# A change to a kernel

A Trainium2 kernel in raw Bass. Each change is traced through the code before it is run; then its result is given, and at the end why.

## The inputs

From the reference program:

~~~python
kernel_name = 'mk_vit_tower_cls_d2_tok_img1024_r4_761f64'
~~~

The reference program's inputs, by name, type and shape:

~~~text
x: float32 [16, 3, 96, 96]
cls_tok: float32 [1, 1, 256]
L0_tok_Wp: float32 [768, 256]
L0_tok_bp: float32 [256]
L0_tok_ln1_g: float32 [768]
L0_tok_ln1_b: float32 [768]
L0_tok_ln2_g: float32 [256]
L0_tok_ln2_b: float32 [256]
L0_attn_Wq: float32 [256, 256]
L0_attn_bq: float32 [256]
L0_attn_Wk: float32 [256, 256]
L0_attn_bk: float32 [256]
L0_attn_Wv: float32 [256, 256]
L0_attn_bv: float32 [256]
L0_attn_Wo: float32 [256, 256]
L0_attn_bo: float32 [256]
L0_ffn_centroids: float32 [8, 256]
L0_ffn_ln_g: float32 [8, 256]
L0_ffn_ln_b: float32 [8, 256]
L0_ffn_w1: float32 [8, 1024, 256]
L0_ffn_b1: float32 [8, 1024]
L0_ffn_w2: float32 [8, 256, 1024]
L0_ffn_b2: float32 [8, 256]
L1_attn_w_q: float32 [256, 256]
L1_attn_w_k: float32 [256, 256]
L1_attn_w_v: float32 [256, 256]
L1_attn_w_o: float32 [256, 256]
L1_ffn_router_w: float32 [256, 8]
L1_ffn_router_b: float32 [8]
L1_ffn_w1: float32 [8, 256, 2048]
L1_ffn_w2: float32 [8, 1024, 256]
~~~

## The kernel

This version passes the check below. Parts that the changes do not touch are left out, as marked.

~~~python
from contextlib import ExitStack
import numpy as np
import concourse.bass as bass
from concourse import mybir
P = 128
IMAGES, CHANNELS, SIDE, PATCH = 16, 3, 96, 16
GRID = SIDE // PATCH
SEQ = GRID * GRID + 1
TOKENS = IMAGES * SEQ
TILES = -(-TOKENS // P)
ROWS = TILES * P
D = 256
DC = D // P
PD = PATCH * PATCH * CHANNELS
PC = PD // P
HEADS, HD = 16, 16
PAIRS = IMAGES // 2
PW = 2 * SEQ
HALF = TOKENS // 2
QPAD = 64
EXPERTS, FF = 8, 1024
FC = FF // P
# ... lines 23 to 26 left out
STATIC = EXPERTS - 2
WIN = P
SPILLS = (TOKENS - 1) // WIN
LAST_BLOCK = STATIC + 1 + SPILLS
DUMP = (LAST_BLOCK + 1) * WIN
SLOTS = DUMP + 2 * P
EPS = 1e-5
SCALE = HD ** -0.5
NEG = -1e30
WARM_MATMULS = 16
HALF_EVEN = 12582912.0
# ... lines 38 to 40 left out
ALU = mybir.AluOpType
ACT = mybir.ActivationFunctionType
AX = mybir.AxisListType
def constant_columns():
# ... lines 45 to 57 left out
    tables = {
# ... lines 59 to 62 left out
        "causal": np.tile(causal, (1, 8)),
# ... lines 64 to 70 left out
        "ones": np.ones((P, P)),
        "first": np.broadcast_to(EXPERTS - np.arange(EXPERTS), (P, EXPERTS)),
        "full": np.broadcast_to(WIN * np.arange(1, 1 + SPILLS), (P, SPILLS)),
        "own_window": np.broadcast_to(WIN * own_block, (P, EXPERTS)),
# ... lines 75 to 91 left out
CONST, CONST_ROWS, CONST_AT = constant_columns()
CONST_FIRST = P + TILES
def vit_tower(nc, xp, cls_ln2b, Wp, ln1, bp, ln2_g, const, const_rows, wa0, ba0, wo0, bo0, cent, w1_0, w2_0, par_0, b2_0,
              wa1, router, router_b, w1_1, w2_1, out):
    with ExitStack() as ctx:
        def sb(name, shape, dt=F32):
            return ctx.enter_context(nc.sbuf_tensor(name, shape, dt))
        def sem(name):
            return ctx.enter_context(nc.semaphore(name))
        slots_in = nc.dram_tensor("slots_in", [SLOTS, D], F32)
        slots_out = nc.dram_tensor("slots_out", [SLOTS, D], F32)
        slot_row = nc.dram_tensor("slot_row", [P, TILES], F32)
        cst = sb("cst", [P, CONST.shape[1]])
        def table(name, rows=P):
            a, b = CONST_AT[name]
            return cst[0:rows, a:b]
# ... lines 108 to 211 left out
        psum = ctx.enter_context(nc.psum_tensor("psum", [P, 8, 512], F32))
        block = None
        S = {}
        def s(name):
            if name not in S:
                S[name] = sem(name)
            return S[name]
        class Chain:
            def __init__(self, eng, name):
                self.eng, self.sem, self.n, self.base = eng, s(name), 0, 0
            def __call__(self, ins):
                ins.then_inc(self.sem, 1)
                self.n += 1
                self.eng.wait_ge(self.sem, self.base + self.n)
            def post(self, ins):
                ins.then_inc(self.sem, 1)
                self.n += 1
                return self.n
            def until(self, ticket):
                self.eng.wait_ge(self.sem, ticket)
            def loop(self, index, per):
                self.start, self.per = self.n, per
                self.base = index * per
            def again(self, offset):
                self.n = self.start + offset
            def end(self, count):
                self.base, self.n = 0, self.start + count
# ... lines 239 to 263 left out
        def zeros_sync(sp):
            sp.wait_ge(s("zeros"), 1)
            for slots in (slots_in, slots_out):
                sp.dma_start(slots[:, :].rearrange("(w p) d -> p w d", p=P),
                             zero[:].rearrange("p (o d) -> p o d", o=1).to_broadcast([P, SLOTS // P, D])).then_inc(s("slots_zeroed"), 16)
        ZEROED = 32
        def norm_vector(dve, do, src, dst, eps_done, prepare=None):
            made, counted = {}, {}
            for i in range(TILES + 2):
                if i < TILES and prepare is not None:
                    made[i] = do.post(prepare(i))
                if 1 <= i <= TILES:
# ... lines 276 to 287 left out
        EMBED_STAGES = [("patch", 0), ("patch", 1), ("patch_norm", 0), ("patch", 2), ("patch_norm", 1), ("patch", 3), ("patch_norm", 2),
                        ("patch", 4), ("patch_norm", 3), ("bias", 0), ("y", 0), ("patch_norm", 4), ("y", 1), ("h", 0), ("y", 2), ("x", 0),
                        ("h", 1), ("y", 3), ("x", 1), ("h", 2), ("y", 4), ("x", 2), ("h", 3), ("h", 4), ("x", 3), ("weights", 0), ("x", 4)]
        POWERS_OF = {"patch": 0, "y": 1, "h": 2}
        NORMS = 3 * TILES
        EMBED_POWERS = [stage for stage in EMBED_STAGES if stage[0] in POWERS_OF]
        def embed_vector(dve, do):
# ... lines 295 to 298 left out
            def centred(i):
                return sc[:, i % 2, 0, 0:D]
            def mean_of(kind, i):
                return mv3[:, POWERS_OF[kind], i, 0:1]
            def rstd_of(kind, i):
                return rstd3[:, POWERS_OF[kind], i:i + 1]
            def statistics(kind, i, src, groups=1):
                width = src.shape[-1] // groups
                for g in range(groups):
                    counted = do.post(nc.vector.bn_stats(stats[:, i, g, :], src[:, g * width:(g + 1) * width]))
                do.until(counted)
                do(nc.vector.bn_aggr(mv3[:, POWERS_OF[kind], i, :], stats[:, i, 0:groups, :]))
                nc.vector.tensor_scalar(veps3[:, POWERS_OF[kind], i:i + 1], mv3[:, POWERS_OF[kind], i, 1:2], EPS, None,
                                        ALU.add).then_inc(s("veps_ready"), 1)
            def power_done(kind, i):
                dve.wait_ge(s("rstd_ready"), EMBED_POWERS.index((kind, i)) + 1)
            for stage, i in EMBED_STAGES:
# ... lines 316 to 322 left out
                elif stage == "bias":
                    dve.wait_ge(s("in_rows"), 48)
                    dve.wait_ge(s("bias_ps"), 1)
                    nc.vector.tensor_tensor(bp_s[:], psum[:, 7, 0:D], bp_s[:], ALU.add).then_inc(s("bias_row"), 1)
                    dve.wait_ge(s("bias_row"), 1)
                elif stage == "weights":
                    weight_means_vector(dve)
                elif stage == "y":
                    dve.wait_ge(s("y_ps"), i + 1)
                    nc.vector.tensor_tensor(x[:, i, :], psum[:, 4 + i % 2, 0:D], bp_s[:], ALU.add).then_inc(s("y_read"), 1)
                    dve.wait_ge(s("y_read"), i + 1)
                    statistics("y", i, x[:, i, :])
                elif stage == "h":
# ... lines 336 to 341 left out
                    dve.wait_ge(s("cls_ps"), i + 1)
                    nc.vector.scalar_tensor_tensor(out=h[:, i, :], in0=centred(i), scalar=rstd_of("y", i), in1=psum[:, 6 + i % 2, 0:D],
                                                   op0=ALU.mult, op1=ALU.add).then_inc(s("h_made"), 1)
                    dve.wait_ge(s("h_made"), i + 1)
# ... lines 346 to 350 left out
        def residual_bias_vector(dve, do):
            dve.wait_ge(s("in_attn0"), 64)
            dve.wait_ge(s("x_normed"), TILES)
            for i in range(TILES):
                last = do.post(nc.vector.tensor_tensor(h[:, i, :], h[:, i, :], bo0_s[:], ALU.add))
            do.until(last)
        def embed_gpsimd(pool):
            pool.wait_ge(s("in_first"), 16)
            for n, (kind, i) in enumerate(EMBED_POWERS):
                k = POWERS_OF[kind]
                pool.wait_ge(s("veps_ready"), n + 1)
                nc.gpsimd.tensor_tensor(rstd3[:, k, i:i + 1], veps3[:, k, i:i + 1], table("minus_half")[:, 0:1],
                                        ALU.pow).then_inc(s("rstd_ready"), 1)
        def two_banks(c):
            b = 2 * (c % 2)
            return psum[:, b:b + 2, :].rearrange("p b n -> p (b n)")[:, 0:ROWS]
        def patch_banks(i):
            b = 2 * (i % 2)
            return psum[:, b:b + 2, :].rearrange("p b n -> p (b n)")[:, 0:PD]
        def tile_bank(i):
            return psum[:, i, 0:D]
        def embed_scalar(act, do):
            act.wait_ge(s("in_embed"), 32)
# ... lines 374 to 385 left out
        def turned_bank(i):
            return i if i < 3 else 10 - i
        def turn_embedded_tensor(pe, i):
            pe.wait_ge(s("x_normed"), i + 1)
            for c in range(DC):
                last = nc.tensor.transpose(bank(turned_bank(i))[:, c * P:(c + 1) * P], x[:, i, c * P:(c + 1) * P], ident)
            last.then_inc(s("turned_ps"), 1)
        def turn_embedded_scalar(act, i):
            act.wait_ge(s("turned_ps"), i + 1)
            nc.scalar.activation(xT[:, :, i * P:(i + 1) * P], bank(turned_bank(i))[:, 0:DC * P].rearrange("p (c n) -> p c n", n=P),
                                 ACT.Copy).then_inc(s("turned"), 1)
        def embed_tensor(pe):
            def turn(i):
                pe.wait_ge(s("patch_normed"), i + 1)
                if i >= 2:
                    pe.wait_ge(s("patchT"), i - 1)
                for c in range(PC):
                    last = nc.tensor.transpose(patch_banks(i)[:, c * P:(c + 1) * P], patches[:, i, c * P:(c + 1) * P], ident)
                last.then_inc(s("patchT_ps"), 1)
            def embed(i):
                pe.wait_ge(s("patchT"), i + 1)
                if i == 0:
                    pe.wait_ge(s("wpg_ready"), PC)
                if i >= 2:
                    pe.wait_ge(s("y_read"), i - 1)
                for c in range(PC):
                    last = nc.tensor.matmul(psum[:, 4 + i % 2, 0:D], patchT[:, c, i * P:(i + 1) * P], wpg_s[:, c, :],
                                            start=(c == 0), stop=(c == PC - 1))
                last.then_inc(s("y_ps"), 1)
            def row_constants(i):
                if i >= 2:
                    pe.wait_ge(s("h_made"), i - 1)
                nc.tensor.matmul(psum[:, 6 + i % 2, 0:D], patch_row[:, i * P:(i + 1) * P], cls_s[:],
                                 start=True, stop=True).then_inc(s("cls_ps"), 1)
            pe.wait_ge(s("zeros"), 1)
            for _ in range(WARM_MATMULS // 2):
                nc.tensor.matmul(psum[:, 7, 0:D], zero[:, 0:P], zero[:], start=True, stop=True)
            pe.wait_ge(s("in_first"), 16)
            turn(0)
            pe.wait_ge(s("in_embed"), 32)
            for c in range(PC):
                last = nc.tensor.matmul(psum[:, 7, 0:D], ln1_s[:, 1, c:c + 1].to_broadcast([P, P]), wp_s[:, c, :], start=(c == 0), stop=(c == PC - 1))
            last.then_inc(s("bias_ps"), 1)
            turn(1)
            embed(0)
            turn(2)
            embed(1)
            turn(3)
            pe.wait_ge(s("in_const"), 32)
            pe.wait_ge(s("in_rows"), 48)
            row_constants(0)
            pe.wait_ge(s("bias_row"), 1)
            row_constants(1)
            embed(2)
            turn(4)
            row_constants(2)
            embed(3)
            row_constants(3)
            embed(4)
            row_constants(4)
            quant_weights_tensor(pe)
            for i in range(3):
                turn_embedded_tensor(pe, i)
        def turn_tensor(pe, src, normed, turned):
            for i in range(TILES):
                pe.wait_ge(s("x_normed"), normed * TILES + i + 1)
                for c in range(DC):
                    last = nc.tensor.transpose(psum[:, i, c * P:(c + 1) * P], src[:, i, c * P:(c + 1) * P], ident)
                last.then_inc(s("turned_ps"), 1)
        def turn_scalar(act, dst, turned):
            for i in range(TILES):
                act.wait_ge(s("turned_ps"), turned * TILES + i + 1)
                nc.scalar.activation(dst[:, :, i * P:(i + 1) * P], psum[:, i, 0:DC * P].rearrange("p (c n) -> p c n", n=P),
                                     ACT.Copy).then_inc(s("turned"), 1)
        swapped = patches[:].rearrange("p t d -> p (t d)")[:, 2 * DC * ROWS:2 * DC * ROWS + 4 * HALF].rearrange("p (s n) -> p s n", n=HALF)
        def bank(b, parts=P):
            return psum[0:parts, b, :]
        def keep_warm(pe, b, count):
            for _ in range(count):
                nc.tensor.matmul(bank(b)[:, 0:8 * SEQ], identb[:], causal_b[:], start=True, stop=True)
        def attention(layer):
            done = layer * PAIRS
            read = layer * (PAIRS + 2) + 2
            L = f"_a{layer}"
            src = xT if layer == 0 else xTb
            weights = wa0_s if layer == 0 else wq1_s
            Q, K, V = 0, 1, 2
            halves = range(2)
            values = [("v", V, c, half) for half in halves for c in range(DC)]
            def queries_keys(half):
                return [("qk", g, c, half) for c in range(DC) for g in (Q, K)]
            by_key = [("t", p) for p in range(PAIRS)]
            if layer == 0:
                units = values[0:2] + queries_keys(0) + by_key[0:4] + values[2:4] + by_key[4:8] + queries_keys(1)
            else:
                units = values + queries_keys(0) + by_key + queries_keys(1)
            banks = 6 if layer == 0 else 8
            def read_count(upto, kind):
                return sum(unit[0] == kind for unit in units[:upto + 1])
            def unit_psum(n, parts=P):
                return psum[0:parts, n % banks, :]
            def project_tensor(pe):
                for n, unit in enumerate(units):
                    if n >= banks:
                        kind = units[n - banks][0]
                        pe.wait_ge(s(f"{kind}_read" + L), read_count(n - banks, kind))
                    if layer == 0 and n == 0:
                        pe.wait_ge(s("turned"), 3)
                    if layer == 0 and n == 4:
                        pe.wait_ge(s("y_read"), TILES)
                    if layer == 0 and n == 5:
                        pe.wait_ge(s("wmean_ready"), 1)
                    if layer == 0 and n == 6:
                        turn_embedded_tensor(pe, 3)
                        turn_embedded_tensor(pe, 4)
                    if layer == 0 and n == 10:
                        pe.wait_ge(s("turned"), TILES)
                    if unit[0] == "t":
                        p = unit[1]
                        pe.wait_ge(s("v_read" + L), DC * (p // (PAIRS // 2) + 1))
                        for j in range(2):
                            for c in range(DC):
                                last = nc.tensor.transpose(
                                    unit_psum(n, PW)[:, j * D + c * P:j * D + (c + 1) * P],
                                    vT[:, c, 2 * p + j, :, :].rearrange("p o k -> p (o k)"), ident)
                    else:
                        _, g, c, half = unit
                        for k in range(DC):
                            last = nc.tensor.matmul(unit_psum(n)[:, 0:HALF], weights[:, k, g, c * P:(c + 1) * P],
                                                    src[:, k, half * HALF:(half + 1) * HALF], start=(k == 0), stop=(k == DC - 1))
                    last.then_inc(s("unit" + L), 1)
            def values_twice(c, half):
                return vT[:, c, half * IMAGES // 2:(half + 1) * IMAGES // 2, :, :]
            def twice(tokens):
                return tokens.rearrange("p (i o k) -> p i o k", o=1, k=SEQ).to_broadcast([P, IMAGES // 2, 2, SEQ])
            turns = [unit for unit in units if unit[0] == "qk"]
            def rotated_part(n):
                _, g, c, half = turns[n]
                return (qr if g == Q else kr)[:, c, half * HALF:(half + 1) * HALF]
            def swap_sync(sp):
                for n in range(len(turns)):
                    sp.wait_ge(s("qk_read" + L), n + 1)
                    if n >= 4:
                        sp.wait_ge(s("rotated"), n - 3)
                    for odd in range(2):
                        sp.dma_start(swapped[odd:P:2, n % 4, :], rotated_part(n)[1 - odd:P:2, :]).then_inc(s(f"swapped{n % 4}"), 16)
            def rotate_vector(dve, half):
                images = lambda a: a.rearrange("p (i k) -> p i k", k=SEQ)
                over_images = lambda name: table(name).rearrange("p (o k) -> p o k", o=1).to_broadcast([P, IMAGES // 2, SEQ])
                for n in range(4 * half, 4 * half + 4):
                    dve.wait_ge(s(f"swapped{n % 4}"), 32 * (n // 4 + 1))
                    nc.vector.tensor_tensor(images(rotated_part(n)), images(rotated_part(n)), over_images("cos"), ALU.mult)
                    nc.vector.tensor_tensor(images(swapped[:, n % 4, :]), images(swapped[:, n % 4, :]), over_images("sin"),
                                            ALU.mult).then_inc(s("products"), 1)
            def project_vector(dve):
                for n, unit in enumerate(units):
                    if unit[0] == "v":
                        _, g, c, half = unit
                        dve.wait_ge(s("unit" + L), n + 1)
                        nc.vector.tensor_tensor(values_twice(c, half), twice(unit_psum(n)[:, 0:HALF]),
                                                twice(invT[:, half * HALF:(half + 1) * HALF]), ALU.mult).then_inc(s("v_read" + L), 1)
                    if unit[0] == "qk":
                        _, g, c, half = unit
                        dve.wait_ge(s("unit" + L), n + 1)
                        nc.vector.tensor_tensor(rotated_part(turns.index(unit)), unit_psum(n)[:, 0:HALF],
                                                invT[:, half * HALF:(half + 1) * HALF], ALU.mult).then_inc(s("qk_read" + L), 1)
            def add_gpsimd(pool, half):
                for n in range(4 * half, 4 * half + 4):
                    pool.wait_ge(s("products"), n + 1)
                    nc.gpsimd.tensor_tensor(rotated_part(n), rotated_part(n), swapped[:, n % 4, :], ALU.add).then_inc(s("rotated"), 1)
            def first_spreads(pool):
                pool.wait_ge(s("rotated") if layer == 0 else s("qk_read" + L), len(turns) // 2)
                spread_gpsimd(pool, 0, 0)
                spread_gpsimd(pool, 1, 1)
            def project_scalar(act):
                for n, unit in enumerate(units):
                    if layer == 0 and n == 6:
                        turn_embedded_scalar(act, 3)
                        turn_embedded_scalar(act, 4)
                    if unit[0] == "v" and layer == 0:
                        _, g, c, half = unit
                        act.wait_ge(s("unit" + L), n + 1)
                        nc.scalar.activation(values_twice(c, half), twice(unit_psum(n)[:, 0:HALF]), ACT.Identity,
                                             bias=ba0_s[:, V, c:c + 1]).then_inc(s("v_read" + L), 1)
                    if unit[0] == "qk" and layer == 0:
                        _, g, c, half = unit
                        act.wait_ge(s("unit" + L), n + 1)
                        nc.scalar.activation(rotated_part(turns.index(unit)), unit_psum(n)[:, 0:HALF], ACT.Identity,
                                             bias=ba0_s[:, g, c:c + 1]).then_inc(s("qk_read" + L), 1)
                    if unit[0] == "t":
                        p = unit[1]
                        act.wait_ge(s("unit" + L), n + 1)
                        nc.scalar.activation(vD[:, 2 * p:2 * p + 2, :], unit_psum(n, PW).rearrange("p (j d) -> p j d", d=D),
                                             ACT.Copy).then_inc(s("t_read" + L), 1)
            def scores_psum(buf):
                return psum[:, 2 * buf:2 * buf + 2, 0:8 * SEQ]
            def scores_tensor(pe, p, buf):
                pe.wait_ge(s("kM_ready"), done + p + 1)
                if not early(p):
                    pe.wait_ge(s("sc_read"), done + p - 1)
                keep_warm(pe, 2 * buf, 2 + 2 * layer)
                for c in range(DC):
                    columns = slice(c * 4 * SEQ, (c + 1) * 4 * SEQ)
                    for j in range(2):
                        rows = slice(64 * j, 64 * j + QPAD)
                        for r in range(2):
                            if layer == 0:
                                block = slice(64 * r, 64 * r + QPAD)
                                nc.tensor.matmul(bank(2 * buf + r)[rows, columns], identb[block, block], causal_b[block, columns],
                                                 start=True, stop=False)
                            last = nc.tensor.matmul(bank(2 * buf + r)[rows, columns], qW[64 * r:64 * r + 64, buf, c, j, :],
                                                    kM[64 * r:64 * r + 64, buf, c, j, :, :].rearrange("p a k -> p (a k)"),
                                                    start=(layer == 1), stop=True)
                last.then_inc(s("sc_ps"), 1)
            def early(p):
                return isinstance(p, int) and p < 2
            def turn_probs_tensor(pe, p, buf):
                pe.wait_ge(s("exp"), done + p + 1)
                if not (isinstance(p, int) and p == 0):
                    pe.wait_ge(s("pT_ready"), done + p)
                for g in range(8):
                    last = nc.tensor.transpose(bank(4 + g // 4, PW)[:, (g % 4) * P:(g % 4 + 1) * P],
                                               prob[:, buf, 2 * g:2 * g + 2, :].rearrange("p a k -> p (a k)"), ident)
                last.then_inc(s("pT_ps"), 1)
            def output_tensor(pe, p, buf):
                pe.wait_ge(s("pT_ready"), done + p + 1)
                pe.wait_ge(s("vM_ready"), done + p + 1)
                dst = bank(6 + buf)
                for g in range(8):
                    r, c, hp = g // 4, (g // 2) % 2, g % 2
                    row = 64 * r + 32 * hp
                    for j in range(2):
                        nc.tensor.matmul(dst[row:row + 32, c * PW + j * SEQ:c * PW + (j + 1) * SEQ],
                                         vM[:, buf, j, c * P + row:c * P + row + 32],
                                         pT[:, buf, g, 64 * j:64 * j + SEQ], start=True, stop=True, tile_position=(0, row))
                    last = nc.tensor.matmul(dst[row:row + 32, (DC + c) * PW:(DC + c + 1) * PW], table("head2", PW)[:, 0:2 * HD],
                                            pT[:, buf, g, :].rearrange("p (j q) -> p j q", j=2)[:, :, 0:SEQ],
                                            start=True, stop=True, tile_position=(0, row))
                last.then_inc(s("o_ps"), 1)
            def tensor(pe):
                pe.wait_ge(s("identb_ready"), 1)
                project_tensor(pe)
                for kind in ("qk", "t", "v"):
                    pe.wait_ge(s(f"{kind}_read" + L), read_count(len(units), kind))
                keep_warm(pe, 6, 8)
                scores_tensor(pe, 0, 0)
                scores_tensor(pe, 1, 1)
                keep_warm(pe, 6, 10)
                turn_probs_tensor(pe, 0, 0)
                with pe.Fori(1, PAIRS // 2) as u:
                    for b in range(2):
                        p = u * 2 + b
                        scores_tensor(pe, p, b)
                        turn_probs_tensor(pe, p - 1, 1 - b)
                        output_tensor(pe, p - 2, b)
                def finish(i):
                    pe.wait_ge(s("o_read"), read + min(PAIRS, -(-(i + 1) * P // PW)))
                    if i == TILES - 1:
                        pe.wait_ge(s("pT_ready"), done + PAIRS)
                    for c in range(DC):
                        if layer == 0:
                            last = nc.tensor.matmul(tile_bank(i), oT[:, c, i * P:(i + 1) * P], wo0_s[:, c, :], start=(c == 0), stop=(c == DC - 1))
                        else:
                            last = nc.tensor.transpose(tile_bank(i)[:, c * P:(c + 1) * P], oT[:, c, i * P:(i + 1) * P], ident)
                    last.then_inc(s("finished" + L), 1)
                pe.wait_ge(s("sc_read"), done + PAIRS - 1)
                finish(0)
                finish(1)
                turn_probs_tensor(pe, PAIRS - 1, 1)
                keep_warm(pe, 3, 6)
                output_tensor(pe, PAIRS - 2, 0)
                finish(2)
                keep_warm(pe, 3, 6)
                output_tensor(pe, PAIRS - 1, 1)
                keep_warm(pe, 5, 12)
                finish(3)
                finish(4)
            def softmax_vector(dve, p, buf):
                heads = lambda a: a.rearrange("p r (n k) -> p r n k", k=SEQ)
                dve.wait_ge(s("sc_ps"), done + p + 1)
                nc.vector.reduce_max(smax[:, buf], heads(scores_psum(buf)), AX.X).then_inc(s("smax"), 1)
                dve.wait_ge(s("smax"), done + p + 1)
                if not early(p):
                    dve.wait_ge(s("exp"), done + p - 1)
                nc.vector.tensor_tensor(heads(sc[:, buf]), heads(scores_psum(buf)),
                                        smax[:, buf].rearrange("p r (n o) -> p r n o", o=1).to_broadcast([P, 2, 8, SEQ]),
                                        ALU.subtract).then_inc(s("sc_read"), 1)
            def output_vector(dve, p, buf):
                dve.wait_ge(s("o_ps"), done + p + 1)
                nc.vector.reciprocal(srec[:], bank(6 + buf)[:, DC * PW:2 * DC * PW]).then_inc(s("srec"), 1)
                dve.wait_ge(s("srec"), done + p + 1)
                dst = oT[:, :, bass.ds(p * PW, PW)]
                raw = bank(6 + buf)[:, 0:DC * PW].rearrange("p (c n) -> p c n", n=PW)
                rec = srec[:].rearrange("p (c n) -> p c n", n=PW)
                if layer == 0:
                    nc.vector.tensor_tensor(dst, raw, rec, ALU.mult).then_inc(s("o_read"), 1)
                else:
                    nc.vector.scalar_tensor_tensor(out=dst, in0=raw, scalar=wmean[:, 2:3], in1=rec, op0=ALU.mult,
                                                   op1=ALU.mult).then_inc(s("o_read"), 1)
                dve.wait_ge(s("o_read"), read + p + 1)
            def vector(dve, do):
                if layer == 0:
                    rotate_vector(dve, 0)
                    residual_bias_vector(dve, do)
                else:
                    project_vector(dve)
                for p in range(2):
# ... lines 693 to 696 left out
                dve.wait_ge(s("o_read"), read)
                with dve.Fori(1, PAIRS // 2) as u:
                    for b in range(2):
                        p = u * 2 + b
                        softmax_vector(dve, p, b)
                        output_vector(dve, p - 2, b)
                output_vector(dve, PAIRS - 2, 0)
                output_vector(dve, PAIRS - 1, 1)
            def spread_gpsimd(pool, p, buf):
                if not early(p):
                    pool.wait_ge(s("sc_ps"), done + p - 1)
                pair = lambda a: a[:, :, bass.ds(p * PW, PW)].rearrange("p c (j k) -> p c j k", k=SEQ)
                nc.gpsimd.tensor_copy(qW[:, buf, :, :, 0:SEQ], pair(qr))
                for c in range(DC):
                    last = nc.gpsimd.tensor_tensor(
                        kM[:, buf, c, :, :, :],
                        kr[:, c, bass.ds(p * PW, PW)].rearrange("p (j o k) -> p j o k", o=1, k=SEQ).to_broadcast([P, 2, 4, SEQ]),
                        table("head4").rearrange("p (o a u) -> p o a u", o=1, u=1).to_broadcast([P, 2, 4, SEQ]), ALU.mult)
                last.then_inc(s("kM_ready"), 1)
            def gpsimd(pool):
                if layer == 0:
                    add_gpsimd(pool, 0)
                first_spreads(pool)
                spread_gpsimd(pool, 2, 0)
                spread_gpsimd(pool, 3, 1)
                if layer == 0:
                    add_gpsimd(pool, 1)
                pool.wait_ge(s("rotated") if layer == 0 else s("qk_read" + L), len(turns))
                with pool.Fori(2, PAIRS // 2) as u:
                    for b in range(2):
                        spread_gpsimd(pool, u * 2 + b, b)
            def mask_values_scalar(act, p, buf):
                act.wait_ge(s("o_read"), read + p - 1)
                of_heads = lambda a, odd: a.rearrange("p j (n a d) -> p (j n) a d", a=2, d=HD)[:, :, odd, :]
                for odd in range(2):
                    last = nc.scalar.activation(of_heads(vM[:, buf], odd), of_heads(vD[:, bass.ds(p * 2, 2), :], odd), ACT.Copy,
                                                scale=table("head2", PW)[:, odd * HD:odd * HD + 1])
                last.then_inc(s("vM_ready"), 1)
            def scalar(act):
                def step(p, buf):
# ... lines 737 to 739 left out
                    nc.scalar.activation(prob[:, buf].rearrange("p n k -> p (n k)"), sc[:, buf].rearrange("p r n -> p (r n)"), ACT.Exp,
                                         scale=SCALE if layer == 0 else qk_scale[:, 0:1]).then_inc(s("exp"), 1)
                    if not (isinstance(p, int) and p == 0):
                        mask_values_scalar(act, p - 1, 1 - buf)
                    act.wait_ge(s("pT_ps"), done + p + 1)
                    if not early(p):
                        act.wait_ge(s("o_ps"), done + p - 1)
                    nc.scalar.activation(pT[:, buf], psum[0:PW, 4:6, :].rearrange("p b (g n) -> p (b g) n", n=P),
                                         ACT.Copy).then_inc(s("pT_ready"), 1)
                project_scalar(act)
                act.wait_ge(s("t_read" + L), PAIRS)
                step(0, 0)
                step(1, 1)
                with act.Fori(1, PAIRS // 2) as u:
                    for b in range(2):
                        step(u * 2 + b, b)
                mask_values_scalar(act, PAIRS - 1, 1)
            return tensor, vector, gpsimd, scalar, swap_sync
        attn0 = attention(0)
        attn1 = attention(1)
        def moe(layer):
            L = f"_m{layer}"
# ... lines 762 to 764 left out
            HC = F1 // P
            SLOT, EARLY, RING = (SLOT0, EARLY0, RING0) if layer == 0 else (SLOT1, EARLY1, RING1)
            LOOPED, EXTRA, LAST = STATIC % RING, EXPERTS % RING, (EXPERTS - 1) % RING
            def w1_slot(slot):
                return arena[:, slot * SLOT:slot * SLOT + DC * F1]
            def w2_slot(slot):
                return arena[:, slot * SLOT + DC * F1:(slot + 1) * SLOT]
            def loads_before(slot):
                return len([e for e in range(EXPERTS) if e % RING == slot])
            def load_count(engine):
                return engine.value_load(winexp_i[0:1, SPILLS + 2:SPILLS + 3], min_val=1, max_val=1 + SPILLS)
            def load_pairs(engine):
                return engine.value_load(winexp_i[0:1, SPILLS + 3:SPILLS + 4], min_val=1, max_val=1 + SPILLS // 2)
            def load_seconds(engine):
                return engine.value_load(winexp_i[0:1, SPILLS + 4:SPILLS + 5], min_val=0, max_val=(1 + SPILLS) // 2)
            def tail_windows(engine, body):
                engine.wait_ge(s("table" + L), 1)
                count, pairs = load_count(engine), load_pairs(engine)
                with engine.Fori(0, pairs) as u:
                    body(u * 2 + STATIC, u, 0)
                    with engine.If(u * 2 + 1 < count):
                        body(u * 2 + STATIC + 1, u, 1)
                return count + STATIC
            def logits_tensor(pe):
                pe.wait_ge(s("in_moe0" if layer == 0 else "in_moe1"), 48 if layer == 0 else 32)
                for i in range(TILES):
                    pe.wait_ge(s("turned"), (1 + layer) * TILES + i + 1)
                    for c in range(DC):
                        last = nc.tensor.matmul(bank(7)[:, i * EXPERTS:(i + 1) * EXPERTS], xT[:, c, i * P:(i + 1) * P],
                                                logit_w[:, c, :], start=(c == 0), stop=(c == DC - 1))
                last.then_inc(s("logits" + L), 1)
                pe.wait_ge(s("hot" + L), 1)
                nc.tensor.matmul(bank(5)[:, 0:EXPERTS], table("earlier"), mine[:], start=True, stop=True)
                nc.tensor.matmul(bank(6)[:, 0:EXPERTS], table("ones"), mine[:], start=True, stop=True).then_inc(s("ranks" + L), 1)
                keep_warm(pe, 4, WARM_MATMULS)
            def route_vector(dve, do):
                T8 = [P, TILES, EXPERTS]
# ... lines 802 to 816 left out
                do(nc.vector.tensor_tensor(r1[:], ranked, per_row(top[:]), ALU.is_equal))
                do(nc.vector.tensor_tensor(r1[:], r1[:], per_expert(table("first")), ALU.mult))
                do(nc.vector.reduce_max(rsmall[:], r1[:], AX.X))
                do(nc.vector.tensor_tensor(hot[:], r1[:], per_row(rsmall[:]), ALU.is_equal))
# ... lines 821 to 883 left out
            def route_scalar(act):
                act.wait_ge(s("gate_in" + L), 1)
                if layer == 0:
                    nc.scalar.activation(gate[:], gate[:], ACT.Exp, scale=-1.0).then_inc(s("gate_exp" + L), 1)
                    act.wait_ge(s("rstd_ready"), NORMS + 2)
                    for i in range(TILES):
                        nc.scalar.activation(xd[:, i, :], x[:, i, :], ACT.Copy, scale=rstd[:, i:i + 1]).then_inc(s("inner_normed"), 1)
                else:
                    nc.scalar.activation(lexp[:], lexp[:], ACT.Exp).then_inc(s("gate_exp" + L), 1)
# ... lines 893 to 901 left out
                def store(w, u, b):
                    pool.wait_ge(s("z_ready" + L), w + 1)
                    pool.dma_start(slots_out[bass.ds(w * WIN, WIN), :], zw[:, b, :]).then_inc(s(f"z_stored{b}" + L), 16)
# ... lines 905 to 915 left out
            def load_weights(sp, e, slot):
                for dst, src in ((w1_slot(slot), w1), (w2_slot(slot), w2)):
                    sp.dma_start(dst, src[bass.ds(e, 1), :, :].rearrange("e p n -> (e p) n")).then_inc(s(f"w_in{slot}" + L), 16)
            def early_sync(sp):
                if layer == 1:
                    sp.wait_ge(s("y_moe"), TILES)
                    for i in range(TILES):
                        sp.wait_ge(s(f"z_back{i}"), 16)
                for e in range(EARLY):
                    load_weights(sp, e, e)
            def load_b2(sp, e, b):
                if layer == 0:
                    sp.dma_start(b2_s[:, b, :], b2_0[bass.ds(e, 1), :].to_broadcast([P, D])).then_inc(s(f"b2_in{b}"), 16)
            def weights_sync(sp):
                sp.wait_ge(s("o_ps"), (1 + layer) * PAIRS)
                for e in range(EARLY, RING):
                    load_weights(sp, e, e)
# ... lines 933 to 939 left out
                for e in range(STATIC):
# ... lines 941 to 944 left out
                    if e + RING < EXPERTS:
                        sp.wait_ge(s("win_done" + L), e + 1)
                        load_weights(sp, e + RING, e)
                    if e + 2 < EXPERTS - 1 and layer == 0:
                        sp.wait_ge(s("z_ready" + L), e + 1)
                        load_b2(sp, e + 2, e % 2)
                def load(w, u, b, slot, spilt):
                    e = sp.value_load(winexp_i[0:1, bass.ds(spilt, 1)], min_val=0, max_val=EXPERTS - 1)
                    sp.wait_ge(s("xw_used" + L), u * 2 + EXPERTS)
                    sp.dma_start(xw[:, b, :], slots_in[bass.ds(w * WIN, WIN), :]).then_inc(s(f"xw_in{b}" + L), 16)
                    if layer == 0:
                        sp.wait_ge(s("hid_ready" + L), (w - 1) * FC)
                        sp.dma_start(par_s[:, EXPERTS if b == 1 else STATIC, :], par_0[bass.ds(e, 1), :, :].rearrange("e p n -> (e p) n")).then_inc(s(f"par_in{b}"), 16)
                    sp.wait_ge(s("win_done" + L), w - 1)
                    load_weights(sp, e, slot)
                    if layer == 0:
                        sp.wait_ge(s("z_ready" + L), w - 1)
                        load_b2(sp, e, b)
# ... lines 963 to 971 left out
            def turned_rows(b):
                return bank(7 * b)[:, 0:DC * P]
            def expert_tensor(pe):
                def select_rows(b):
                    rows = xd if layer == 0 else x
                    for c in range(DC):
                        for i in range(TILES):
                            last = nc.tensor.matmul(turned_rows(b)[:, c * P:(c + 1) * P], rows[:, i, c * P:(c + 1) * P],
                                                    chosen[:, i, b * WIN:(b + 1) * WIN], start=(i == 0), stop=(i == TILES - 1))
                    last.then_inc(s("xw_used" + L), 1)
                def turn_rows(b, arrived, taken):
                    pe.wait_ge(s(f"xw_in{b}" + L), arrived)
                    pe.wait_ge(s("xwT_ready" + L), taken)
                    for c in range(DC):
                        last = nc.tensor.transpose(turned_rows(b)[:, c * P:(c + 1) * P], xw[:, b, c * P:(c + 1) * P], ident)
                    last.then_inc(s("xw_used" + L), 1)
# ... lines 988 to 1000 left out
                def output(into, slot, hids):
                    w2v = w2_slot(slot).rearrange("p (f n) -> p f n", n=D)
                    for f in range(FC):
                        pe.wait_ge(s("hid_ready" + L), hids + f + 1)
                        last = nc.tensor.matmul(bank(into)[:, 0:D], hid[:, f, :], w2v[:, f, :], start=(f == 0), stop=(f == FC - 1))
                    last.then_inc(s("win_done" + L), 1)
# ... lines 1007 to 1023 left out
                def window(w, u, b):
                    slot = LOOPED if b == 0 else EXTRA
                    pe.wait_ge(s(f"w_in{slot}" + L), u * 32 + 32 * (loads_before(slot) + b))
                    pe.wait_ge(s("xwT_ready" + L), w + 2)
                    hidden(xwT[:, b], slot, w * FC)
                    turn_rows(1 - b, u * 16 + 16 * EXPERTS // 2, w + 1)
                    pe.wait_ge(s("z_ready" + L), w - 1)
                    output(5 + b, slot, w * FC)
# ... lines 1032 to 1041 left out
            def expert_vector(dve, do):
# ... lines 1043 to 1055 left out
                def gated(b, acts):
                    for f in range(FC):
                        dve.wait_ge(s("act_ready" + L), acts + f + 1)
                        nc.vector.tensor_tensor(hid[:, f, :], bank(1 + f % 4)[:, WIN:2 * WIN], act_a[:, f % 2, :],
                                                ALU.mult).then_inc(s("hid_ready" + L), 1)
                def rows_back(b, done, stored_count, b2_count):
                    dve.wait_ge(s("win_done" + L), done)
                    if stored_count is not None:
                        dve.wait_ge(s(f"z_stored{b}" + L), stored_count)
                    if layer == 0:
                        dve.wait_ge(s(f"b2_in{b}"), b2_count)
                        nc.vector.tensor_tensor(zw[:, b, :], bank(5 + b)[:, 0:D], b2_s[:, b, :], ALU.add).then_inc(s("z_ready" + L), 1)
                    else:
                        nc.vector.tensor_copy(zw[:, b, :], bank(5 + b)[:, 0:D]).then_inc(s("z_ready" + L), 1)
                rows_out(0, 1, None, 0)
                rows_out(1, 2, None, 1)
                for e in range(STATIC):
# ... lines 1073 to 1079 left out
                    rows_back(b, e + 1, 16 * (e // 2) if e >= 2 else None, 16 * (e // 2 + 1))
                    if e == 1 and layer == 0:
                        for i in range(TILES):
                            last = do.post(nc.vector.tensor_tensor(h[:, i, :], h[:, i, :], x[:, i, :], ALU.add))
                        do.until(last)
                    if e >= 3 and layer == 0:
                        quant_weights_vector(dve, do, e - 3)
                    if e == 2:
                        dve.wait_ge(s("row_in"), 16 + 16 * layer)
                        nc.vector.tensor_scalar(in_last[:].rearrange("k (t p) -> k t p", p=P), slot_of_token.rearrange("k (p t) -> k t p", t=TILES), table("last_slot"), None, ALU.is_equal).then_inc(s("in_last"), 1)
                def window(w, u, b):
                    if layer == 1:
                        gated(b, w * FC)
                    if layer == 0:
                        dve.wait_ge(s(f"par_in{1 - b}"), u * 16 + 16)
                    rows_out(1 - b, w + 3, w * FC, EXPERTS if b == 0 else STATIC)
                    rows_back(b, w + 1, u * 16 + 16 * STATIC // 2, u * 16 + 16 * EXPERTS // 2)
                last_window = tail_windows(dve, window)
                def add_gathered(i):
                    dve.wait_ge(s(f"z_back{i}"), 16 + 16 * layer)
                    return do.post(nc.vector.scalar_tensor_tensor(out=h[:, i, :], in0=z[:, i, :], scalar=gate[:, i:i + 1], in1=h[:, i, :],
                                                                  op0=ALU.mult, op1=ALU.add))
# ... lines 1102 to 1113 left out
            def expert_scalar(act):
                def window(acts, done, gains):
                    for f in range(FC):
                        act.wait_ge(s("hid_ps" + L), acts + f + 1)
                        src = bank(1 + f % 4)[:, 0:WIN]
                        if layer == 0:
                            if f == 0 and done is not None:
                                act.wait_ge(s("win_done" + L), done)
                            last = nc.scalar.activation(hid[:, f, :], src, ACT.Relu, bias=par_s[:, gains, 2 * DC + f:2 * DC + f + 1])
# ... lines 1123 to 1131 left out
                def tail_window(w, u, b):
                    if layer == 0 and b == 1:
                        act.wait_ge(s("par_in1"), u * 16 + 16)
                    window(w * FC, w, STATIC if b == 0 else EXPERTS)
# ... lines 1136 to 1140 left out
        def quant_weights_scalar(act):
            act.wait_ge(s("in_attn1"), 16)
            for g in range(4):
                if g > 0:
                    act.wait_ge(s("wsum_ready"), g)
                nc.scalar.activation(prob[:].rearrange("p b n k -> p (b n k)")[:, 0:DC * D].rearrange("p (k n) -> p k n", k=DC),
                                     wa1_s[:, :, g, :], ACT.Abs, accum_out=wsum[:, g:g + 1]).then_inc(s("wsum_ready"), 1)
        def weight_means_vector(dve):
            dve.wait_ge(s("wsum_ps"), 1)
            nc.vector.tensor_scalar(wmean[:], bank(5)[:, 500:504], 1.0 / (D * D), 1e-5, ALU.mult, ALU.max).then_inc(s("wmean_ready"), 1)
        def weight_scales_vector(dve, do):
            dve.wait_ge(s("wmean_ready"), 1)
            do(nc.vector.reciprocal(wscale[:], wmean[:]))
            do(nc.vector.tensor_tensor(qk_scale[:], wmean[:, 0:1], wmean[:, 1:2], ALU.mult))
            do(nc.vector.tensor_scalar(qk_scale[:], qk_scale[:], SCALE, None, ALU.mult))
        def quant_weights_vector(dve, do, part):
            for g in range(4):
                if part == 0:
                    step = do.post(nc.vector.tensor_scalar(wa1_s[:, :, g, :], wa1_s[:, :, g, :], wscale[:, g:g + 1], HALF_EVEN, ALU.mult, ALU.add))
                elif part == 1:
                    step = do.post(nc.vector.tensor_scalar(wa1_s[:, :, g, :], wa1_s[:, :, g, :], HALF_EVEN, 1.0, ALU.subtract, ALU.min))
                else:
                    step = do.post(nc.vector.tensor_scalar(wq1_s[:, :, g, :], wa1_s[:, :, g, :], -1.0, None, ALU.max))
            do.until(step)
            if part == 2:
                dve.sem_inc(s("wq1_ready"), 1)
        def quant_weights_tensor(pe):
            pe.wait_ge(s("wsum_ready"), 4)
            pe.wait_ge(s("y_read"), 4)
            nc.tensor.matmul(bank(5)[:, 500:504], table("ones"), wsum[:], start=True, stop=True).then_inc(s("wsum_ps"), 1)
        def quant_vector(dve, do, tile, tag, power, whole=None):
# ... lines 1172 to 1220 left out
            do.until(scaled)
            first = normed - TILES + 1
            for i in range(TILES + 1):
                if i < TILES:
                    do.until(first + i)
                    rounded = do.post(nc.vector.tensor_scalar(z[:, i, :], z[:, i, :], act_s[:, i:i + 1], HALF_EVEN, ALU.mult, ALU.add))
                if i > 0:
# ... lines 1228 to 1230 left out
        def quant_tensor(pe, tag):
            first = 1 if tag == "_x1" else 0
            if tag == "_x1":
                pe.wait_ge(s("z_back3"), 16)
            keep_warm(pe, 6, 3 * WARM_MATMULS // 2 if tag == "_x1" else WARM_MATMULS)
            pe.wait_ge(s("stat" + tag), 1)
            for i in range(TILES):
                last = nc.tensor.matmul(bank(7)[0:IMAGES, first:2], table("of_image")[:, i * IMAGES:(i + 1) * IMAGES], stat2[:, i, first:2],
                                        start=(i == 0), stop=(i == TILES - 1))
            last.then_inc(s("img_ps" + tag), 1)
            keep_warm(pe, 6, 4)
            pe.wait_ge(s("img" + tag), 1)
            for i in range(TILES):
                last = nc.tensor.matmul(bank(7)[:, 8 + 2 * i + first:8 + 2 * i + 2], image_of[:, i * P:(i + 1) * P], img[:, first:2],
                                        start=True, stop=True)
            last.then_inc(s("tok_ps" + tag), 1)
            keep_warm(pe, 6, WARM_MATMULS)
            if tag == "_x1":
                pe.wait_ge(s("spread"), 1)
# ... lines 1250 to 1252 left out
            for i in range(TILES):
# ... lines 1254 to 1259 left out
                if tag == "_x1":
                    keep_warm(pe, 4, 2)
        def turned_bf16(i):
            return psum[:, 5 + i % 2, :].bitcast(BF16)[:, 0:DC * P]
        def quant_scalar(act, tag):
            def whole_numbers(i):
                act.wait_ge(s("rounded" + tag), i + 1)
                nc.scalar.activation(xqb[:, i, :], z[:, i, :], ACT.Identity, bias=minus_half_even[:]).then_inc(s("xq" + tag), 1)
            def channel_major(i):
                act.wait_ge(s("xqT_ps" + tag), i + 1)
                nc.scalar.activation(xTb[:, :, i * P:(i + 1) * P], turned_bf16(i).rearrange("p (c n) -> p c n", n=P),
                                     ACT.Copy).then_inc(s("xqT" + tag), 1)
# ... lines 1272 to 1301 left out
            def power():
                pool.wait_ge(s("veps_ready"), powers[0] + 1)
                nc.gpsimd.tensor_tensor(rstd[:], veps[:], table("minus_half"), ALU.pow).then_inc(s("rstd_ready"), 1)
                powers[0] += 1
# ... lines 1306 to 1334 left out
        def _(pe):
            embed_tensor(pe)
            pe.wait_ge(s("in_attn0"), 64)
            attn0[0](pe)
            keep_warm(pe, 6, WARM_MATMULS)
            turn_tensor(pe, x, 1, 1)
            moe0[0](pe)
# ... lines 1342 to 1348 left out
            for i in range(TILES):
# ... lines 1350 to 1352 left out
                last.then_inc(s("y_attn1"), 1)
            keep_warm(pe, 6, WARM_MATMULS)
            turn_tensor(pe, x, 3, 2)
            moe1[0](pe)
# ... lines 1357 to 1363 left out
            def add_projection(i):
                dve.wait_ge(s("finished_a0"), i + 1)
                return nc.vector.tensor_tensor(h[:, i, :], tile_bank(i), h[:, i, :], ALU.add)
# ... lines 1367 to 1369 left out
            def add_expert(i):
                do.until(add_gathered(i))
                dve.wait_ge(s("y_moe"), i + 1)
                return nc.vector.scalar_tensor_tensor(out=h[:, i, :], in0=bank(1 + i)[:, 0:D], scalar=gate[:, i:i + 1], in1=h[:, i, :],
                                                      op0=ALU.mult, op1=ALU.add)
# ... lines 1375 to 1381 left out
            def add_projection1(i):
                dve.wait_ge(s("y_attn1"), i + 1)
                return nc.vector.scalar_tensor_tensor(out=h[:, i, :], in0=tile_bank(i), scalar=rsmall[:, i:i + 1], in1=h[:, i, :],
                                                      op0=ALU.mult, op1=ALU.add)
# ... lines 1386 to 1392 left out
def kernel(**inputs):
# ... lines 1394 to 1396 left out
    def rows(w):
        return w.reshape(w.shape[0] // P, P, *w.shape[1:]).swapaxes(0, 1)
    def col(v):
        return v.reshape(-1, P).T
# ... lines 1401 to 1436 left out
    for name, array in arrays.items():
        array = np.ascontiguousarray(array)
        arrays[name] = array
        args[name] = nc.dram_tensor(name, array.shape, mybir.dt.from_np(array.dtype), kind="ExternalInput").ap()
    out = nc.dram_tensor("out", (TOKENS, D), F32, kind="ExternalOutput").ap()
# ... lines 1442 to 1445 left out
~~~

## The check

Each version is built for the chip and then run in the instruction-level simulator with its race detector on. The run must end, and the outputs must be finite and agree with the reference within bounds. A version can fail by a data race, a semaphore race, a deadlock, NaN or inf, wrong values, a read of memory that it has not written, or a refusal by the build. The simulator fills memory that was never written with NaN and refuses most reads of bytes that still belong to an earlier tile.

## Change 1, to the kernel above

~~~diff
--- before.py
+++ after.py
@@ -483,10 +483,14 @@
             def read_count(upto, kind):
                 return sum(unit[0] == kind for unit in units[:upto + 1])
             def unit_psum(n, parts=P):
-                return psum[0:parts, n % banks, :]
-            def project_tensor(pe):
-                for n, unit in enumerate(units):
-                    if n >= banks:
+                return psum[0:parts, unit_bank(n), :]
+            def unit_bank(n):
+                return 4 + n - LATE if layer == 0 and n >= LATE else n % banks
+            LATE = len(units) - len(queries_keys(1))
+            def project_tensor(pe, first=0, end=len(units)):
+                for n in range(first, end):
+                    unit = units[n]
+                    if banks <= n < LATE + 2:
                         kind = units[n - banks][0]
                         pe.wait_ge(s(f"{kind}_read" + L), read_count(n - banks, kind))
                     if layer == 0 and n == 0:
@@ -624,12 +628,20 @@
                 last.then_inc(s("o_ps"), 1)
             def tensor(pe):
                 pe.wait_ge(s("identb_ready"), 1)
-                project_tensor(pe)
+                if layer == 0:
+                    project_tensor(pe, 0, LATE + 2)
+                    pe.wait_ge(s("t_read" + L), PAIRS)
+                    scores_tensor(pe, 0, 0)
+                    project_tensor(pe, LATE + 2)
+                    scores_tensor(pe, 1, 1)
+                else:
+                    project_tensor(pe)
                 for kind in ("qk", "t", "v"):
                     pe.wait_ge(s(f"{kind}_read" + L), read_count(len(units), kind))
-                keep_warm(pe, 6, 8)
-                scores_tensor(pe, 0, 0)
-                scores_tensor(pe, 1, 1)
+                if layer == 1:
+                    keep_warm(pe, 6, 8)
+                    scores_tensor(pe, 0, 0)
+                    scores_tensor(pe, 1, 1)
                 keep_warm(pe, 6, 10)
                 turn_probs_tensor(pe, 0, 0)
                 with pe.Fori(1, PAIRS // 2) as u:
~~~

### Trace

1. The hunks in order.
 - `unit_psum` now uses `unit_bank(n)`: for layer 0 and `n >= LATE` it gives bank `4 + n - LATE`, otherwise `n % banks`.
 - `LATE = len(units) - len(queries_keys(1))`.
 - `project_tensor` takes `first` and `end`, and its reuse wait is guarded by `banks <= n < LATE + 2` instead of `n >= banks`. This touches the PSUM banks of the units and the waits on `v_read`, `qk_read` and `t_read`.
 - `tensor` splits layer 0: units up to `LATE + 2`, a wait on `t_read`, scores 0, the remaining units, scores 1. Layer 1 still calls `project_tensor(pe)` whole and keeps its scores after the read waits.

2. Numbers for layer 0. `values[0:2]` are n=0,1; `queries_keys(0)` are 2..5; four `t` are 6..9; `values[2:4]` are 10,11; four `t` are 12..15; `queries_keys(1)` are 16..19. So there are 20 units and `LATE` = 16. Banks for 16..19 become 4,5,6,7 (formerly 4,5,0,1). `project_scalar` reads through the same `unit_psum`, so writer and reader agree on the bank.

3. Layer 0 reuse waits. For n=6 the wait covers unit 0, and for n=12 it covers unit 6. For n=16 it covers unit 10 (a `v` in bank 4), and for n=17 unit 11 (bank 5). Units 18 and 19 wait for nothing. Do banks 6 and 7 have an open reader?
 - `turned_bank(3)` is 7 and `turned_bank(4)` is 6, both written at n=6 and read by `turn_embedded_scalar`.
 - At n=10 `pe.wait_ge(s("turned"), TILES)` runs, and the fourth and fifth increments come from those reads.
 - The earlier `row_constants` results there were read by the `h` stages, which `EMBED_STAGES` places before `("x", 3)` and `("x", 4)`. `turn_embedded_tensor` waits for `x_normed` 4 and 5.
 Banks 6 and 7 are free.

4. Layer 0 scores 0 writes banks 0 and 1, including its `keep_warm(pe, 0, 2)`. Their last units are 12 and 13, both `t`. The new `pe.wait_ge(s("t_read" + L), PAIRS)` demands 8, so both reads are complete. Units 0, 1, 6 and 7 were covered by the waits at n=6, 7, 12 and 13. Scores 1 uses banks 2 and 3, last held by units 14 and 15, also `t`. That is covered by the same count of 8.

5. Can the new layer 0 order hang?
 - Scores 0 needs `kM_ready` 1. This comes from `first_spreads`, which waits for `rotated` 4, which needs `products` 1..4 from `rotate_vector(dve, 0)`, fed by `swap_sync` from `qk_read` 1..4.
 - Those reads are of units 2..5, issued long before. ACT reaches the `t` units before units 16..19, so `t_read` 8 does not depend on units 18 and 19.
 - GpSimd's spread 2 waits for `sc_ps` 1 and spread 3 for 2. PE supplies 2 after units 18 and 19, which wait on nothing.
 - `add_gpsimd(pool, 1)` comes afterwards. Lines 693 to 696 of `vector` are not shown, so the placement of the second rotation is not judged.
 No cycle appears in the printed lines.

6. Layer 0 after scores 1: the loop waits `qk_read` 8, `t_read` 8 and `v_read` 4. Only then come `keep_warm(pe, 6, 10)` on bank 6 (unit 18) and `turn_probs_tensor` into banks 4 and 5 (units 16, 17). Those reads are waited for. The dropped `keep_warm(pe, 6, 8)` carried no semaphore.

7. Numbers for layer 1. `units` is 4 `v` (0..3), 4 `qk` (4..7), 8 `t` (8..15), 4 `qk` (16..19); `banks` = 8; `LATE` = 16. `unit_bank` gives `n % 8`, since its first condition requires layer 0. The new guard has no layer test: `banks <= n < LATE + 2` means 8 <= n < 18.
 - n=8: waits for unit 0, `v_read` 1.
 - n=12: unit 4, `qk_read` 1.
 - n=16: unit 8, `t_read` 1, bank 0.
 - n=17: unit 9, `t_read` 2, bank 1.
 - n=18: bank 2, no wait. The old code waited for unit 10, `t_read` 3.
 - n=19: bank 3, no wait. The old code waited for unit 11, `t_read` 4.

8. Does another line order the overwritten reads? Unit 10 is `("t", 2)`: PE transposes into bank 2, and ACT reads it with `act.wait_ge(s("unit" + L), n + 1)` followed by `nc.scalar.activation(vD[:, 2 * p:2 * p + 2, :], unit_psum(n, PW)...)`, which increments `t_read`. In layer 1 the `v` and `qk` units are read by DVE, so ACT's project work is just the eight `t` reads in order. Before n=18 PE has established only `t_read` 2, hence the reads of units 8 and 9. The `t` units' own waits are on `v_read`; n=12..15 wait on `qk_read`. None of these increments follows ACT's read of unit 10. The qk branch issues its matmuls straight after the guard, with no further wait.

9. Do the later waits close it? `pe.wait_ge(s(f"{kind}_read" + L), read_count(...))` for `t` runs after `project_tensor(pe)` returns, past the writes of units 18 and 19. The suspicion therefore remains: PE writes `bank(2)[:, 0:HALF]`, 296 columns over 128 partitions, while ACT's read of columns 0:512 over 74 partitions may be unfinished or unstarted. Unit 19 and bank 3 have the same relation with `("t", 3)`.

10. What overlap means. The Trainium skill's PSUM page says hardware does not arbitrate a TensorE write against a ScalarE read in one bank and quadrant: it raises a collision error, and the reader mostly gets wrong data. It asks for a semaphore guard per bank and quadrant. PE and ACT are independent queues, so program position gives no order between them. A schedule in which ACT happens to be ahead would keep the values right, yet the accesses would still be unordered for a race detector.

11. Weighing. Layer 0, the visible target of the change, closes: banks 6 and 7 through `turned`, banks 0..3 through `t_read` 8. The fault is in layer 1, where the shared guard drops the `t_read` 3 and 4 waits for units 18 and 19. The missing order is present on every schedule, while wrong values would need PE to write before ACT's read is finished. The forecast is a PSUM data race between PE's layer 1 projection and ACT's `vD` copies.

Verdict before the run: it fails with a data race (chance of passing: 6 in 100).

### Result

The version failed with a data race.

~~~text
PsumBankConflict: PSUM bank conflict (core 0): PE WRITE(psum) and the earlier Activation READ(psum) both use PSUM bank 2, partitions 0-31, and nothing orders them: the earlier instruction is Activation instruction #164 and engine PE is only synchronized with Activation instructions through #163.
Prior Instruction I-1431 : ACT Activation wait:S[unit_a1]>=11 out=[dt.float32@arena_set+17152:[[24576, 74], [1, 512]]] in=[dt.float32@psum_set+1024:[[4096, 74], [1, 512]], 0, 1, 0] func=ActivationFunctionType.Copy  update:S[t_read_a1]++1
Current Instruction I-3149 :  PE Matmult out=[dt.float32@psum_set+1024:[[4096, 128], [1, 296]]] in=[dt.bfloat16@xTb_set+296:[[1280, 128], [1, 296]], dt.bfloat16@wq1_s_set+128:[[2048, 128], [1, 128]]] start_tensor_calc=True stop_tensor_calc=False tile_size=(128, 128) tile_position=(0, 0) 
~~~

## Trying a fix

Steps 7 and 8 found it: Activation #164, waiting for unit_a1 >= 11, is the bank 2 read of unit 10; PE's 296-column write is unit 18, synchronized only through #163. The guard must restore layer 1's t_read waits and keep layer 0's exemption.

~~~diff
--- before.py
+++ after.py
@@ -491,5 +491,5 @@
                 for n in range(first, end):
                     unit = units[n]
-                    if banks <= n < LATE + 2:
+                    if n >= banks and (layer == 1 or n < LATE + 2):
                         kind = units[n - banks][0]
                         pe.wait_ge(s(f"{kind}_read" + L), read_count(n - banks, kind))
~~~

In layer 1, units 18 and 19 again wait for t_read 3 and 4, which cover the reads of banks 2 and 3. Those reads depend on units 10 and 11, issued earlier, so no cycle arises. Layer 0 keeps its new order, and the failing instructions lie in layer 1, after its projections. A fault later in layer 1 is the remaining risk, and a small one, since the patched code there issues the same waits as the original. Chance of passing: 94 in 100.

The patched version passed the check.

The run confirms that the restored waits order layer 1's bank reuse and that nothing later fails in the check; the patched version was not run on a chip. The failing write is itself one of layer 1's projections, unit 18, and does not come after them. The patch cures the fault. It gives up no part of the change: layer 0 keeps its bank map and its scores between the projections, and layer 1 gets back the waits it had. No other printed place needs mending.

## Why change 1 failed

The rule that decides the case comes from the message and the Trainium skill's PSUM page: two engines on one bank and quadrant need an order. Before the change, `if n >= banks:` gave both layers that order for every reused bank. By that page an overlap on a chip raises a collision error and the reader mostly gets wrong data, so a run on a chip can go wrong. Whether these accesses would actually overlap is not run.

The trace in hindsight. Step 7 decided it, by carrying the shared guard into layer 1; steps 8 and 9 hold too, and showed that no other line orders the reads. Step 5 left the second rotation open because `vector` is partly left out. The patched version keeps the layer 0 reordering and completes, so the simulator finds neither a deadlock nor an unordered access there; for a chip that is not run. The conflict on bank 3 between units 11 and 19, named in step 9, is not in the message; the code gives it the same missing order, and the restored wait removes it.

To carry over. When a bank-reuse wait is narrowed for one layer's new bank map in code that both layers share, run the guard with the other layer's bank count and confirm that each write to a reused bank is still ordered after the bank's last read, by that wait or by another.
